# A change to a kernel

A Trainium2 kernel in raw Bass. Each change is traced through the code before it is run; then its result is given, and at the end why.

## The inputs

The reference program's inputs, by name, type and shape:

~~~text
x: float32 [16, 64, 512]
ctx_4096: float32 [16, 64, 512]
pos_BxS2: int32 [16, 64]
mask_BxSxS2_ik0: int32 [16, 64, 64]
mask_1x1xSxS2_ff0: float32 [1, 1, 64, 64]
g_xattn: float32 [2]
g_ffn: float32 [2]
L0_xattn_Wq: float32 [512, 4096]
L0_xattn_Wk: float32 [512, 1024]
L0_xattn_Wv: float32 [512, 1024]
L0_xattn_Wo: float32 [4096, 512]
L0_ffn_gate_w: float32 [16, 512]
L0_ffn_u: float32 [896, 512]
L0_ffn_g: float32 [896, 512]
L0_ffn_d: float32 [512, 896]
L1_xattn_Wq: float32 [4096, 512]
L1_xattn_Wk: float32 [1024, 512]
L1_xattn_Wv: float32 [1024, 512]
L1_xattn_Wo: float32 [512, 4096]
L1_xattn_q_norm_w: float32 [128]
L1_xattn_k_norm_w: float32 [128]
L1_ffn_A: float32 [4, 16, 512]
L1_ffn_B: float32 [4, 512, 16]
L1_ffn_Wr: float32 [4, 512]
~~~

## The kernel

This version passes the check below. Parts that the changes do not touch are left out, as marked.

~~~python
from contextlib import ExitStack
import concourse.bass as bass
import numpy as np
from concourse import mybir
P = 128
B, S, E = 16, 64, 512
T = B * S
NT = T // P
KC = E // P
H, G, D = 32, 8, 128
J = H // G
GB = 4
NB = G // GB
BW = GB * D
HALF = T // 2
PAIRS = NT // 2
JS = J * S
SC = PAIRS * JS
QB = 32
NQ = SC // QB
MAX_POS, THETA = 512, 10000.0
NX, INTER = 16, 56
FI = NX * INTER
FT = FI // P
FH = FI // 2
# ... lines 26 to 28 left out
LM = LX * LR
# ... lines 30 to 32 left out
Q_SCALE = float(1.0 / np.sqrt(D))
# ... lines 34 to 42 left out
def rope_constants():
    inv = np.float32(1.0) / np.float32(THETA) ** (np.arange(0, D, 2, dtype=np.float32) / np.float32(D))
# ... lines 45 to 47 left out
def build(nc, x, ctx_t, pos, mask0, mask1, gate_in, wq0, wq1, wk0, wk1, wv0, wv1, wo0, wo1, up_t, rglu_t, down_t,
# ... lines 49 to 62 left out
    with stack:
# ... lines 64 to 73 left out
        (cos_q, sin_q, ident, ones, gates_in, gates, eps_ln, eps_rms, zero_b, ln_buf, ln_stats_sb, ln_mv,
         ln_sd_sb, ln_rs_sb) = alloc(
            stack, ("cos_q", [P, T], F32), ("sin_q", [P, T], F32), ("ident", [P, P], F32), ("ones", [P, P], F32),
# ... lines 77 to 79 left out
        mask_i, = alloc(stack, ("mask_i", [P, 2, PAIRS, 2, QB], I32))
        mask1_sb, qk_in, qk_w, _ = alloc(stack, ("mask1_sb", [P, 2, QB], F32), ("qk_in", [P, 2], F32), ("qk_w", [P, 1], F32),
# ... lines 82 to 88 left out
        with ExitStack() as a:
            wq_raw, wq_hi, wq_lo = alloc(a, ("wq_raw", [P, KC, J * D], F32), ("wq_hi", [P, KC, J * D], FR), ("wq_lo", [P, KC, J * D], FR))
# ... lines 91 to 94 left out
        with ExitStack() as a:
            _, l_lg, l_top, l_rep, l_ex, l_sum, l_rec, l_m, mT = alloc(
                a, ("pad_lora", [P, KC, J * D], F32), ("l_lg", [P, NT, 8], F32), ("l_top", [P, NT, 8], F32), ("l_rep", [P, NT, 8], F32),
# ... lines 98 to 100 left out
        with ExitStack() as here:
# ... lines 102 to 111 left out
            with ExitStack() as a:
                rope_rows, = alloc(a, ("rope_rows", [P, NT, 2 * D], F32))
# ... lines 114 to 129 left out
        with ExitStack() as here:
# ... lines 131 to 133 left out
            pT, p_hi, p_lo, v_hi, v_lo = alloc(
                here, ("pT", [P, SC], F32), ("p_hi", [P, SC], FR), ("p_lo", [P, SC], FR), ("v_hi", [P, NT, D], FR), ("v_lo", [P, NT, D], FR))
            with ExitStack() as a:
                wo_last_b0, = alloc(a, ("wo_last_b0", [P, 2, E], FR))
            r_t, r_s, r_q, r_pad, s_sb, p_sb = alloc(
                here, ("r_t", [P, SC // 2], F32), ("r_s", [P, NQ], F32),
                ("r_q", [P, NQ], F32), ("r_pad", [P, SC // 2 - 2 * NQ], F32), ("s_sb", [P, SC], F32), ("p_sb", [P, SC], F32))
            kT, qT = alloc(here, ("kT", [P, 2, HALF], F32), ("qT", [P, 2, J, HALF], F32))
            with ExitStack() as a:
                q_t1, q_t2 = alloc(a, ("q_t1", [P, 2, HALF], F32), ("q_t2", [P, 2, HALF], F32))
            q_sq, _ = alloc(here, ("q_sq", [P, J, HALF], F32), ("pad_router", [P, 2 * KC * NX], F32))
# ... lines 145 to 161 left out
        for per_unit, names in ((1, "scored s_turned s_masked mx_part s_max s_shifted p_exp sm_part sm_all p_rec "
                                    "p_normed p_turned p_hi p_lo"),
                                (J, "q_done q_rot o_done o_hi o_lo y_done y_added")):
# ... lines 165 to 193 left out
        def ln_sd(act, c, h, parts=HALVES):
            act.wait_ge(*c("moments", parts[h][1]))
            own = slice(*parts[h])
            nc.scalar.activation(ln_sd_sb[:, own], ln_mv[:, own, 1], ACT.Sqrt, bias=eps_ln[:, 0:1]).then_inc(c["sd"], 1)
        def ln_rs(dve, c, h, parts=HALVES):
            dve.wait_ge(*c("sd", h + 1))
            own = slice(*parts[h])
            nc.vector.reciprocal(ln_rs_sb[:, own], ln_sd_sb[:, own]).then_inc(c["rs"], 1)
        def ln_rs_act(act, c, h, parts=HALVES):
            act.wait_ge(*c("moments", parts[h][1]))
            own = slice(*parts[h])
# ... lines 205 to 241 left out
        def prep_sync(sp):
            c = prep
            for k in range(KC):
                sp.dma_start(kw_raw[0][:, k, :], wv0[0, :, k, :]).then_inc(kv[f"first{k}"], 16)
                sp.dma_start(c_raw[:, k, 0:HALF], ctx_t[0, k]).then_inc(c[f"ctx{k}"], 16)
            for k in range(KC):
                sp.dma_start(c_raw[:, k, HALF:T], ctx_t[1, k]).then_inc(c[f"ctx{KC + k}"], 16)
# ... lines 249 to 253 left out
        def prep_pool(pool):
            c = prep
            nc.gpsimd.memset(ones[:, :], 1.0).then_inc(c["ones"], 1)
# ... lines 257 to 259 left out
            nc.gpsimd.memset(eps_rms[:, :], D * EPS).then_inc(c["consts"], 1)
# ... lines 261 to 269 left out
        def prep_dve(dve):
# ... lines 271 to 276 left out
            nc.vector.tensor_tensor(pos_f[:, :], pos_f[:, :], pos_t[:, :], ALU.add).then_inc(c["pos_ok"], 1)
# ... lines 278 to 281 left out
            for m in range(2 * KC):
# ... lines 283 to 290 left out
                own = slice(half * HALF, (half + 1) * HALF)
                nc.vector.tensor_tensor(cT_lo[:, k, own], c_raw[:, k, own], cT_hi[:, k, own].bitcast(F32), ALU.subtract).then_inc(c["ctx_lo"], 1)
        def prep_act(act):
# ... lines 294 to 297 left out
            for m in range(2 * KC):
# ... lines 299 to 303 left out
                own = slice(half * HALF, (half + 1) * HALF)
                if m == 0:
                    own = slice(2 * P, HALF)
                nc.scalar.activation(cT_hi[:, k, own], c_raw[:, k, own], ACT.Copy).then_inc(c["ctx_hi"], 1)
        def tables_pe(pe, h):
# ... lines 309 to 313 left out
            for kind in range(2):
                for t in range(PAIRS):
                    last = nc.tensor.transpose(ps_b[2 + kind][:, t * P:(t + 1) * P], rope_rows[:, h * PAIRS + t, kind * D:(kind + 1) * D], ident[:, :])
                last.then_inc(c["tables_t"], 1)
        def tables_act(act, h):
            for kind in range(2):
                act.wait_ge(prep["tables_t"], 2 * h + kind + 1)
                nc.scalar.activation((cos_q, sin_q)[kind][:, h * HALF:(h + 1) * HALF], ps_b[2 + kind][:, :], ACT.Copy).then_inc(prep["tables"], 1)
# ... lines 322 to 330 left out
        def kv_sync_spill(sp, n):
            c = kv
            kind, lay, cb = BLOCKS[n]
            own = slice(cb * GB, (cb + 1) * GB)
# ... lines 335 to 338 left out
            elif kind == "k":
                for half in range(2):
                    tok = slice(half * HALF, (half + 1) * HALF)
                    sp.wait_ge(c["k_staged1"], NT * cb + PAIRS * (half + 1))
                    sp.dma_start(kT_dram[1, own, :, tok].rearrange("g p t -> p g t"), kT_st[:, :, tok]).then_inc(c["k_spilled"], 16)
            else:
# ... lines 345 to 347 left out
                for st, dr in ((vs_hi, v_hi_dram), (vs_lo, v_lo_dram)):
                    for g in range(GB):
                        sp.dma_start(dr[lay, cb * GB + g, :, :].rearrange("p (i d) -> p i d", d=D), st[:, :, g * D:(g + 1) * D].bitcast(F32)).then_inc(c["v_spilled"], 16)
        LATE_PARTS = ((0, 4), (4, 6), (6, NT - 1), (NT - 1, NT))
        LATE_SPILLS = 16 * 2 * NT
        def kv_sync_late(sp, part):
# ... lines 354 to 359 left out
            for i in range(i0, i1):
                for st, dr in ((vs_hi, v_hi_dram), (vs_lo, v_lo_dram)):
                    sp.dma_start(dr[lay, cb * GB:(cb + 1) * GB, :, i * D:(i + 1) * D].rearrange("g p d -> p g d"),
                                 st[:, i, :].bitcast(F32).rearrange("p (g d) -> p g d", d=D)).then_inc(c["v_late"], 16)
        def kv_sync(sp):
            for n in range(len(BLOCKS)):
# ... lines 366 to 368 left out
                elif n % 2 == 0:
# ... lines 370 to 380 left out
        def kv_keys_t(pe, cb, i):
# ... lines 382 to 385 left out
            for g in range(GB):
                last = nc.tensor.transpose(ps_b[2 + i % 2][:, g * P:(g + 1) * P], k_t1[:, i % 2, g * D:(g + 1) * D], ident[:, :])
# ... lines 388 to 400 left out
        def kv_late_tile(pe, i):
# ... lines 402 to 405 left out
            elif i < 6:
# ... lines 407 to 410 left out
        def kv_pe(pe):
            c = kv
            pe.wait_ge(prep["ones"], 1)
            for n in range(WARM):
                nc.tensor.matmul(ps_b[2][:, 0:P], ones[:, :], ones[:, :], start=True, stop=True)
            for k in range(KC):
                parts = (("hi", "hi"), ("hi", "lo"), ("lo", "hi"))
                for ctx_part, w_part in parts:
# ... lines 419 to 421 left out
                    elif w_part == "lo":
# ... lines 423 to 434 left out
            for n in range(LATE):
# ... lines 436 to 438 left out
                for i in range(NT) if n else range(4, NT):
# ... lines 440 to 442 left out
                    elif i >= 4:
                        kv_consumed(pe, n, i - 4)
                    elif n == 1:
# ... lines 446 to 449 left out
                    if (kind, lay) == ("k", 0):
                        g, half = divmod(i, 2)
                        own, col = slice(half * HALF, (half + 1) * HALF), slice(g * D, (g + 1) * D)
# ... lines 453 to 487 left out
        def kv_act(act):
# ... lines 489 to 496 left out
            def key_norm(cb, n, i):
# ... lines 498 to 502 left out
                nc.scalar.activation(k_ss[:, 1, :], k_ss[:, 0, :], ACT.Sqrt, bias=eps_ln[:, 0:1], scale=1.0 / D).then_inc(c["k_rms"], 1)
# ... lines 504 to 530 left out
        def kv_pool(pool):
# ... lines 532 to 537 left out
            for n in range(LATE):
                kind, lay, cb = BLOCKS[n]
                if (kind, lay) == ("k", 0):
                    for i in range(NT):
# ... lines 542 to 545 left out
                        nc.gpsimd.tensor_tensor(kT_st[:, g, half * HALF:(half + 1) * HALF], k_t1[:, i % 2, :], k_t2[:, i % 2, :],
                                                ALU.add).then_inc(c["k_staged0"], 1)
# ... lines 548 to 554 left out
        def kv_dve(dve):
            c = kv
            half_d = D // 2
            def rotate_key(cb, n, i):
                half = i % 2
                tok = slice(half * HALF, (half + 1) * HALF)
# ... lines 561 to 566 left out
                nc.vector.tensor_tensor(k_t1[:, i % 2, :], bank[:, :], cos_q[:, tok], ALU.mult).then_inc(c["k_cos"], 1)
                nc.vector.tensor_tensor(k_t2[0:half_d, i % 2, :], bank[half_d:D, :], sin_q[half_d:D, tok], ALU.mult).then_inc(c["k_cos"], 1)
                nc.vector.tensor_tensor(k_t2[half_d:D, i % 2, :], bank[0:half_d, :], sin_q[0:half_d, tok], ALU.mult).then_inc(c["k_read0"], 1)
            def normed_key(cb, n, i):
                dve.wait_ge(c["k_sq"], NT * cb + i + 1)
                nc.vector.tensor_reduce(k_ss[:, 0, :], k_sq[:, :].rearrange("p (g d) -> p g d", g=GB), AX, ALU.add).then_inc(c["k_ssq"], 1)
# ... lines 573 to 579 left out
                nc.vector.tensor_tensor(k_t1[:, i % 2, :].rearrange("p (g d) -> p g d", g=GB), kv_banks[i % 4].rearrange("p (g d) -> p g d", g=GB),
                                        wide(k_ss[:, 2, :], D), ALU.mult).then_inc(c["k_done1"], 1)
            for n in range(LATE):
# ... lines 583 to 585 left out
                for i in range(NT):
                    if kind == "v":
                        kv_values_lo(dve, n, i)
                    elif lay == 0:
# ... lines 590 to 610 left out
        def att_wq_high(act, lay, g, j):
# ... lines 612 to 615 left out
            nc.scalar.activation(wq_hi[:, :, j * D:(j + 1) * D], wq_raw[:, :, j * D:(j + 1) * D], ACT.Copy).then_inc(c["wq_hi"], 1)
        def att_wq_low(pool, lay, g, j):
            c = att[lay]
            pool.wait_ge(*c("wq_hi", 4 * g + j + 1))
            nc.gpsimd.tensor_tensor(wq_lo[:, :, j * D:(j + 1) * D], wq_raw[:, :, j * D:(j + 1) * D],
                                    wq_hi[:, :, j * D:(j + 1) * D].bitcast(F32), ALU.subtract).then_inc(c["wq_lo"], 1)
# ... lines 622 to 636 left out
        def att_mask(eng, lay, u, h):
# ... lines 638 to 648 left out
            eng.tensor_tensor(sc, sc, m, ALU.add).then_inc(c["s_masked"], 1)
        def att_shift(eng, lay, u):
            c = att[lay]
            eng.wait_ge(*c("s_max", u + 1))
            sc = s_sb.rearrange("p (n k) -> p n k", k=QB)
            eng.tensor_tensor(sc, sc, wide(mx_c[:, :], QB), ALU.subtract).then_inc(c["s_shifted"], 1)
        def att_normalise(eng, lay, u):
            c = att[lay]
            eng.wait_ge(*c("p_rec", u + 1))
            pr = p_sb.rearrange("p (n k) -> p n k", k=QB)
            eng.tensor_tensor(pr, pr, wide(p_rec[:, :], QB), ALU.mult).then_inc(c["p_normed"], 1)
# ... lines 660 to 663 left out
        def att_sync(sp, lay):
# ... lines 665 to 667 left out
            def load_k(g, h):
                sp.dma_start(kT[:, h, :], kT_dram[lay, g, :, h * HALF:(h + 1) * HALF]).then_inc(c[f"k_in{h}"], 16)
            def load_v(g):
                sp.dma_start(v_hi[:, :, :].bitcast(F32), v_hi_dram[lay, g].rearrange("p (i d) -> p i d", d=D)).then_inc(c["v_in"], 16)
                sp.dma_start(v_lo[:, :, :].bitcast(F32), v_lo_dram[lay, g].rearrange("p (i d) -> p i d", d=D)).then_inc(c["v_in"], 16)
# ... lines 673 to 699 left out
                att_wq_split(sp, lay, 1)
                att_load_wq(sp, lay, 1)
            sp.wait_ge(*c("scored", 1))
            load_k(1, 0)
            att_wq_split(sp, lay, 2)
            att_load_wq(sp, lay, 2)
            def steady(g, wq, k):
                wo_split(g)
                load_wo(g)
                sp.wait_ge(*c("scored", 2 * g))
                load_k(g, 1)
                if k:
                    sp.wait_ge(*c("scored", 2 * g + 1))
                    load_k(g + 1, 0)
                sp.wait_ge(*c("o_done", 8 * g))
                load_v(g)
                if wq:
                    att_wq_split(sp, lay, g + 2)
                    att_load_wq(sp, lay, g + 2)
            for g in range(1, G - 2):
                steady(g, True, True)
            steady(G - 2, False, True)
            steady(G - 1, False, False)
        LN_BESIDE = {0: (), 1: (0, 1), 2: (2, 3), 3: ()}
        def att_steps(eng, step):
            step(0, 0, True, False, False, False)
            step(0, 1, True, True, False, True)
            step(1, 0, True, True, True, False)
            step(1, 1, True, True, True, True)
            with eng.Fori(2, G - 1) as g:
                step(g, 0, True, True, True, False)
                step(g, 1, True, True, True, True)
            step(G - 1, 0, True, True, True, False)
            step(G - 1, 1, True, True, True, False)
        def wo_parts(lay, g, j):
            if not (isinstance(g, int) and g == G - 1):
                return wo_hi[:, j, :], wo_lo[:, j, :]
            hi = wo_last_a[:, j, :] if j < 2 else (wo_last_b0, wo_last_b1)[lay][:, j - 2, :]
            return hi, wo_last_lo[:, j, :]
        def query_bank(lay, h, j):
            return ps_q[(h + 1 + j) % 2 if lay else j % 2]
        def out_bank(u, t):
            late = isinstance(u, int) and u in (2 * G - 3, 2 * G - 2) and t == PAIRS - 1
# ... lines 743 to 748 stand in the diff
                u = 2 * g + h
                n = 4 * u + j
                if h == 0:
                    pe.wait_ge(*c("wq_hi", 4 * g + j + 1))
                    pe.wait_ge(*c("wq_lo", 4 * g + j + 1))
                if lay == 0:
                    if isinstance(g, int) and n < 2:
# ... lines 756 to 772 stand in the diff
                for k in range(4):
                    last = nc.tensor.matmul(sums_bank(h)[k * QB:(k + 1) * QB, :], ones[:, 0:QB], squares[:, k], start=True, stop=True)
# ... lines 775 to 780 stand in the diff
                elif lay:
                    pe.wait_ge(*lns[2]("lo", NT))
                for t in range(PAIRS):
                    for par in range(2):
                        b = (2 * t + par) * S
                        last = nc.tensor.matmul(ps_s[par * S:(par + 1) * S, t * JS:(t + 1) * JS], kT[:, h, b:b + S], qT[:, h, :, b:b + S],
                                                start=True, stop=True)
                last.then_inc(c["scored"], 1)
            def values(u, h, g):
                pe.wait_ge(*c("p_hi", u + 1))
                pe.wait_ge(*c("p_lo", u + 1))
                pe.wait_ge(*c("v_in", 32 * (g + 1)))
                closing = isinstance(u, int) and u >= 2 * G - 2
                if isinstance(u, int) and u == 0:
                    if lay == 0:
                        pe.wait_ge(kv["v_lo"], 2 * NT * NB)
                    else:
                        pe.wait_ge(lora["a_mean"], 1)
                elif not closing:
                    pe.wait_ge(*c("y_added", 4 * u))
                for half in range(2):
                    if closing:
                        pe.wait_ge(*c("y_added", 4 * u - 2 + half if u < 2 * G - 1 else 4 * u - 3 + 2 * half))
                    for tt in range(2):
                        t = 2 * half + tt
                        cols = slice(t * JS, (t + 1) * JS)
                        for n, (v_part, p_part) in enumerate(((v_hi, p_hi), (v_hi, p_lo), (v_lo, p_hi))):
                            for par in range(2):
                                rows = slice(par * S, (par + 1) * S)
                                last = nc.tensor.matmul(ps_b[2 * half + par][:, tt * JS:(tt + 1) * JS], v_part[rows, h * PAIRS + t, :],
                                                        p_part[rows, cols], start=n == 0, stop=n == 2)
                                if tt == 1 and n == 2:
                                    last.then_inc(c["o_done"], 1)
            def project_out(u, h, g, t):
                if t % 2 == 0:
                    pe.wait_ge(*c("o_hi", 4 * u + t + 2))
                    pe.wait_ge(*c("o_lo", 4 * u + t + 2))
                if t == 0 and h == 0:
                    pe.wait_ge(*c("wo_hi", 4 * g + 4))
                    pe.wait_ge(*c("wo_lo", 4 * g + 4))
                for j in range(J):
                    hi, lo = wo_parts(lay, g, j)
                    last = three(out_bank(u, t)[:, :], o_hi[:, t, j, :], o_lo[:, t, j, :], hi, lo, j == 0, j == J - 1)
                last.then_inc(c["y_done"], 1)
            def step(g, h, do_project, do_score, do_finish, next_wq):
                us, up = 2 * g + h - 1, 2 * g + h - 2
                if before_closing(lay, g, h):
                    return
                if lay == 0 and isinstance(g, int) and (g, h) == (0, 0):
                    kv_late_tile(pe, 0)
                    kv_late_tile(pe, 1)
                    kv_keys_t(pe, NB - 1, NT - 1)
                    project(0, 0, 0)
                    project(0, 0, 1)
                    kv_late_tile(pe, 2)
                    project(0, 0, 2)
                    project(0, 0, 3)
                    kv_late_tile(pe, 3)
                    kv_late_tile(pe, 4)
                    return
                if first_scores(lay, g, h):
                    score(0, 0, 0)
                    project(0, 1, 0)
                    kv_late_tile(pe, 5)
                    project(0, 1, 1)
                    kv_late_tile(pe, 6)
                    kv_late_tile(pe, 7)
                    project(0, 1, 2)
                    project(0, 1, 3)
                    return
                if lay == 0 and isinstance(g, int) and (g, h) == (1, 0):
                    project(1, 0, 0)
                    project(1, 0, 1)
                    score(1, 1, 0)
                    values(0, 0, 0)
                    project(1, 0, 2)
                    project(1, 0, 3)
                    for t in range(PAIRS):
                        project_out(0, 0, 0, t)
                    return
# ... lines 861 to 869 stand in the diff
                if do_project:
                    project(g, h, 0)
                if do_score and lay == 0:
                    score(us, 1 - h, g if h else g - 1)
                    if do_finish and values_ahead(lay, g, h):
                        values(up, h, g - 1)
                if do_project:
                    project(g, h, 1)
                    if at_first:
                        ln_turn(pe, lns[2], PAIRS)
                        ln_turn(pe, lns[2], PAIRS + 1)
                    project(g, h, 2)
                    if at_first:
                        ln_turn(pe, lns[2], PAIRS + 2)
                        ln_turn(pe, lns[2], PAIRS + 3)
                if do_finish and not values_ahead(lay, g, h):
                    values(up, h, g - 1)
                if do_project:
                    project(g, h, 3)
                for t in range(PAIRS):
                    if second_first_scores(lay, g, h) and t == 1:
                        lora_mean_pe(pe, False)
                        square_sums(us + 1, 1)
                    if do_finish:
                        project_out(up, h, g - 1, t)
                    if lay == 0 and last_group(g, h) and t == 2:
                        score(2 * G - 2, 0, G - 1)
            if lay == 0:
                pe.wait_ge(*lns[0]("lo", NT))
            else:
                pe.wait_ge(*lns[2]("lo", PAIRS))
# ... lines 901 to 908 stand in the diff
            values(last - 2, 1, G - 2)
            project(G - 1, 1, 3)
            project_out(last - 2, 1, G - 2, 0)
            if lay:
                square_sums(last, 1)
                score(last, 1, G - 1)
                project_out(last - 2, 1, G - 2, 1)
            else:
                project_out(last - 2, 1, G - 2, 1)
                score(last, 1, G - 1)
            project_out(last - 2, 1, G - 2, 2)
            for n in range(2):
                if n and lay:
                    lora_turn(pe, 0)
                values(last - 1 + n, n, G - 1)
                project_out(last - 2 + n, 1 - n, G - 2 + n, PAIRS - 1)
                for t in range(PAIRS if n else PAIRS - 1):
                    project_out(last - 1 + n, n, G - 1, t)
                    for i in LN_BESIDE[t] if n and lay == 0 else ():
                        ln_turn(pe, lns[1], i)
                    beside(n, t)
        def att_act(act, lay, beside):
            c = att[lay]
            def wo_high(g, j):
                act.wait_ge(*c("wo_in", 16 * (g + 1)))
                if not (isinstance(g, int) and g in (0, G - 1)):
                    act.wait_ge(*c("y_done", 8 * g))
                nc.scalar.activation(wo_parts(lay, g, j)[0], wo_raw[:, j, :], ACT.Copy).then_inc(c["wo_hi"], 1)
            def queries(u, h, j):
                act.wait_ge(*c("q_done", 4 * u + j + 1))
                if j == 0 and not (isinstance(u, int) and u == 0):
                    act.wait_ge(*c("ssq", u))
                bank = query_bank(lay, h, j)
                nc.scalar.activation(q_sq[:, j, :], bank[:, :], ACT.Square).then_inc(c["q_sq"], 1)
                nc.scalar.activation(qT[:, h, j, :], bank[:, :], ACT.Copy, scale=qk_w[:, 0:1]).then_inc(c["q_rot"], 1)
            def norms(u):
                act.wait_ge(*c("ssq_all", u + 1))
                if not (isinstance(u, int) and u == 0):
                    act.wait_ge(*c("s_scaled", u))
                nc.scalar.activation(r_q[:, :], r_s[:, :], ACT.Ln, bias=eps_rms[:, 0:1]).then_inc(c["r_ln"], 1)
                act.wait_ge(*c("r_ln", u + 1))
                nc.scalar.activation(r_q[:, :], r_q[:, :], ACT.Exp, bias=zero_b[:, 0:1], scale=-0.5).then_inc(c["r_q"], 1)
            def last_sums(u):
                act.wait_ge(*c("ssq_t", u + 1))
                sums_of = r_t.rearrange("p (n q) -> p n q", q=QB)
                for k in range(4):
                    for qh in range(2):
                        src = 2 * (k // 2) + qh
                        last = nc.scalar.activation(r_s[k * QB:(k + 1) * QB, qh * NQ // 2:(qh + 1) * NQ // 2],
                                                    sums_of[src * QB:(src + 1) * QB, :, 0], ACT.Copy)
# ... lines 959 to 981 left out
            def step(g, h, do_project, do_score, do_finish, next_wq):
                uq, us, up = 2 * g + h, 2 * g + h - 1, 2 * g + h - 2
# ... lines 984 to 1009 left out
                query_ahead = do_score and do_project and lay and h == 0 and not (isinstance(g, int) and g == 1)
                if query_ahead:
                    queries(uq, 0, 0)
                if do_score and lay:
                    norms(us)
                for j in range(J):
# ... lines 1016 to 1024 left out
                    if do_project and lay:
                        if not (query_ahead and j == 0) and not (isinstance(g, int) and (g, h, j) == (1, 0, 0)):
                            queries(uq, h, j)
# ... lines 1028 to 1051 left out
                if second_first_scores(lay, g, h):
                    lora_mean_act(act)
                    queries(uq + 1, 0, 0)
# ... lines 1055 to 1080 left out
        def att_pool(pool, lay):
# ... lines 1082 to 1086 left out
            def rotate(u, h, j):
# ... lines 1088 to 1090 left out
                nc.gpsimd.tensor_tensor(qT[:, h, j, :], q_t1[:, j % 2, :], q_t2[:, j % 2, :], ALU.add).then_inc(c["q_rot"], 1)
            def step(g, h, do_project, do_score, do_finish, next_wq):
                uq, us = 2 * g + h, 2 * g + h - 1
                def added(j):
                    if do_project and lay == 0:
                        rotate(uq, h, j)
# ... lines 1097 to 1156 left out
                split((), (1,))
                if lay and do_score and not before_closing(lay, g, h):
                    att_shift(pool, lay, us)
                added(3)
                split((), (2,))
                if do_score:
                    att_normalise(pool, lay, us)
                split((), (3,))
                if last_group(g, h):
                    wo_low(G - 1, 0)
                    wo_low(G - 1, 1)
                if do_score and lay == 0 and not before_closing(lay, g, h):
                    att_probs_low(pool, lay, us)
            if lay:
                pool.wait_ge(*c("mask_in", 16))
            att_steps(pool, step)
            if lay:
                lora_pool(pool)
            else:
                for t in range(PAIRS - 1):
                    if t == 2:
                        pool.wait_ge(*c("s_shifted", 2 * G))
                    pool.wait_ge(*c("y_added", 4 * (2 * G - 3) + t + 1))
                    nc.gpsimd.tensor_tensor(x_sb[:, PAIRS + t, :], x_sb[:, PAIRS + t, :], wo_raw[:, t, :], ALU.add).then_inc(c["x_part"], 1)
                pool.wait_ge(*c("p_lo", 2 * G))
        def att_dve(dve, lay, beside):
            c = att[lay]
            def rotate(u, h, j):
                n = 4 * u + j
                dve.wait_ge(*c("q_done", n + 1))
                if not (isinstance(u, int) and n < 2):
                    dve.wait_ge(*c("q_rot", n - 1))
                elif n == 0:
                    dve.wait_ge(kv["k_t"], NT * NB)
                tok = slice(h * HALF, (h + 1) * HALF)
                half = D // 2
                nc.vector.tensor_tensor(q_t1[:, j % 2, :], ps_q[j % 2][:, :], cos_q[:, tok], ALU.mult).then_inc(c["q_cos"], 1)
                nc.vector.tensor_tensor(q_t2[0:half, j % 2, :], ps_q[j % 2][half:D, :], sin_q[half:D, tok], ALU.mult).then_inc(c["q_cos"], 1)
                nc.vector.tensor_tensor(q_t2[half:D, j % 2, :], ps_q[j % 2][0:half, :], sin_q[0:half, tok], ALU.mult).then_inc(c["q_read"], 1)
            def turn_scores(u, h):
                dve.wait_ge(*c("scored", u + 1))
                nc.vector.transpose(s_sb[:, :], ps_s[:, :]).then_inc(c["s_turned"], 1)
                if lay == 0 and not (isinstance(u, int) and u == 2 * G - 1):
# ... lines 1200 to 1206 stand in the diff
                if not (isinstance(u, int) and u == 0):
                    dve.wait_ge(*c("r_ln", u))
                sums_of = r_t.rearrange("p (n q) -> p n q", q=QB)
                for k in range(4):
                    for qh in range(2):
# ... lines 1212 to 1218 stand in the diff
                sc = s_sb.rearrange("p (n a k) -> p n a k", a=2, k=QB)
                factors = r_q.rearrange("p (a n) -> p n a", a=2).unsqueeze(3).to_broadcast([P, NQ // 2, 2, QB])
                nc.vector.tensor_tensor(sc, sc, factors, ALU.mult).then_inc(c["s_scaled"], 1)
            def with_other(dst, src, op):
                for k in range(4):
                    own, other = slice(k * QB, (k + 1) * QB), slice((k ^ 1) * QB, ((k ^ 1) + 1) * QB)
                    last = nc.vector.tensor_tensor(dst[own, :], src[own, :], src[other, :], op)
                return last
            def maxima(u):
                dve.wait_ge(*c("s_masked", u + 1))
                nc.vector.tensor_reduce(mx_a[:, :], s_sb.rearrange("p (n k) -> p n k", k=QB), AX, ALU.max).then_inc(c["mx_part"], 1)
                dve.wait_ge(*c("mx_part", u + 1))
                with_other(mx_c, mx_a, ALU.max).then_inc(c["s_max"], 1)
            def sums(u):
                dve.wait_ge(*c("p_exp", u + 1))
                nc.vector.tensor_reduce(sm_a[:, :], p_sb.rearrange("p (n k) -> p n k", k=QB), AX, ALU.add).then_inc(c["sm_part"], 1)
                dve.wait_ge(*c("sm_part", u + 1))
                with_other(sm_c, sm_a, ALU.add).then_inc(c["sm_all"], 1)
                dve.wait_ge(*c("sm_all", u + 1))
                nc.vector.reciprocal(p_rec[:, :], sm_c[:, :]).then_inc(c["p_rec"], 1)
            def turn_probs(u):
                dve.wait_ge(*c("p_normed", u + 1))
                if lay == 0 and isinstance(u, int) and u == 0:
                    dve.wait_ge(kv["v_late"], LATE_SPILLS)
                nc.vector.transpose(pT[:, :], p_sb[:, :]).then_inc(c["p_turned"], 1)
            def out_low(u, n):
                half, par = divmod(n, 2)
                dve.wait_ge(*c("o_hi", 4 * u + n + 1))
                part = (slice(None), slice(2 * half, 2 * half + 2), slice(None), slice(par * S, (par + 1) * S))
                nc.vector.tensor_tensor(o_lo[part], ps_b[n].rearrange("p (t j q) -> p t j q", t=2, j=J),
                                        o_hi[part].bitcast(F32), ALU.subtract).then_inc(c["o_lo"], 1)
            def add_output(u, h, t):
                n = 4 * u + t
                dve.wait_ge(*c("y_done", n + 1))
                if not (isinstance(u, int) and u == 0):
                    dve.wait_ge(*c("y_added", 4 * u if not (isinstance(u, int) and u == 2 * G - 2) else 4 * u - 4))
                i = h * PAIRS + t
                if lay == 0 and isinstance(u, int) and u == 2 * G - 1 and t < PAIRS - 1:
                    dve.wait_ge(c["x_part"], t + 1)
                nc.vector.scalar_tensor_tensor(x_sb[:, i, :], out_bank(u, t)[:, :], gates[:, lay:lay + 1], x_sb[:, i, :],
                                               ALU.mult, ALU.add).then_inc(c["y_added"], 1)
            def step(g, h, do_project, do_score, do_finish, next_wq):
                uq, us, up = 2 * g + h, 2 * g + h - 1, 2 * g + h - 2
                if before_closing(lay, g, h):
                    return
                def rotated(j):
                    if do_project and lay == 0:
                        rotate(uq, h, j)
# ... lines 1267 to 1295 left out
                    return
                if lay == 0 and isinstance(g, int) and (g, h) == (0, 0):
                    kv_values_lo(dve, LATE, 0)
                    kv_values_lo(dve, LATE, 1)
                    rotated(0)
                    rotated(1)
                    kv_values_lo(dve, LATE, 2)
                    rotated(2)
                    rotated(3)
                    kv_values_lo(dve, LATE, 3)
                    kv_values_lo(dve, LATE, 4)
                    return
                if lay == 0 and isinstance(g, int) and (g, h) == (1, 0):
                    rotated(0)
                    att_probs_low(dve, lay, up)
                    rotated(1)
                    turn_scores(us, 1 - h)
                    out_low(up, 0)
                    out_low(up, 1)
                    maxima(us)
                    rotated(2)
                    out_low(up, 2)
                    out_low(up, 3)
                    sums(us)
                    rotated(3)
                    turn_probs(us)
                    for t in range(PAIRS):
                        end(t)
                    return
                rotated(0)
                if do_score:
                    if lay and not (isinstance(g, int) and (g, h) == (1, 0)):
                        turn_sums(us, 1 - h)
                    turn_scores(us, 1 - h)
                    if lay:
                        scale_scores(us)
                if do_finish:
                    out_low(up, 0)
                    out_low(up, 1)
                rotated(1)
                if do_score:
                    maxima(us)
                rotated(2)
                if do_finish:
# ... lines 1340 to 1349 stand in the diff
                if lay == 0 and last_group(g, h):
                    turn_scores(2 * G - 2, 0)
                if lay == 0 and last_group(g, h):
                    maxima(2 * G - 2)
                else:
                    end(3)
                if do_score and lay:
                    att_probs_low(dve, lay, us)
            if lay:
                dve.wait_ge(*c("qk_in", 16))
                nc.vector.tensor_tensor(qk_w[:, :], qk_in[:, 0:1], qk_in[:, 1:2], ALU.mult).then_inc(c["qk_w"], 1)
                ln_stat(dve, lns[2], NT - 1, lambda i: (moe["x_added"], i + 1))
                ln_rs(dve, lns[2], 1)
                ln_second(dve, lns[2])
            att_steps(dve, step)
            last, ln = 2 * G - 1, lns[2 * lay + 1]
            added = lambda i: c("y_added", 2 * (G - 1) * PAIRS + i + 1)
            if lay:
                turn_sums(last - 1, 0)
                turn_scores(last - 1, 0)
                scale_scores(last - 1)
            else:
                rotate(last, 1, 0)
                add_output(last - 3, 0, 3)
                rotate(last, 1, 1)
                sums(last - 1)
            if lay:
                maxima(last - 1)
            out_low(last - 2, 0)
            out_low(last - 2, 1)
            if lay:
                out_low(last - 2, 2)
                out_low(last - 2, 3)
                sums(last - 1)
                add_output(last - 2, 1, 0)
                turn_sums(last, 1)
                turn_probs(last - 1)
                turn_scores(last, 1)
                scale_scores(last)
                att_probs_low(dve, lay, last - 1)
            else:
                rotate(last, 1, 2)
                rotate(last, 1, 3)
# ... lines 1393 to 1451 left out
        def last_hidden(hT, n0, n1):
            return hT[:, n0 // 4, HALF + n0 % 4 * P:HALF + (n0 % 4 + n1 - n0) * P].rearrange("p (n t) -> p n t", t=P)
# ... lines 1454 to 1457 left out
        def split_parts(m):
# ... lines 1459 to 1462 left out
            own = slice(n * P, (n + 1) * P)
            if w == "g":
                own = slice(NX + n * P if n else 0, NX + (n + 1) * P)
# ... lines 1466 to 1491 left out
        def moe_pe(pe):
            c = moe
            def up(i, r, half, between=None):
# ... lines 1495 to 1498 left out
                for bank, hi, lo, name in ((ps_q[half], gT_hi, gT_lo, "g_done"), (ps_b[half], uT_hi, uT_lo, "u_done")):
# ... lines 1500 to 1503 left out
                    elif name == "g_done" and half == 0:
                        pe.wait_ge(c["x_lg"], i)
                    cols = slice(half * FH, (half + 1) * FH) if name == "u_done" else slice(half * (NX + FH), NX + (half + 1) * FH)
                    for k in range(KC):
                        tok = slice(i * P, (i + 1) * P)
                        last = three(bank[:, 0:cols.stop - cols.start], hT_hi[:, k, tok], hT_lo[:, k, tok], hi[:, k, cols], lo[:, k, cols], k == 0, k == KC - 1)
# ... lines 1510 to 1570 left out
        def moe_act(act):
# ... lines 1572 to 1580 left out
            def silu(i, half):
# ... lines 1582 to 1584 left out
                own = slice(NX, NX + FH) if half == 0 else slice(0, FH)
# ... lines 1586 to 1655 left out
        def moe_dve(dve):
            c = moe
            def route(i, r):
# ... lines 1659 to 1663 left out
                nc.vector.scalar_tensor_tensor(x_mid[:, r:r + 1], x_top[:, r, 0:1], x_top[:, r, 1:2], half_less[:, 0:1], ALU.add, ALU.mult).then_inc(c["x_mid"], 1)
# ... lines 1665 to 1671 left out
                nc.vector.scalar_tensor_tensor(x_w[:, r, :], x_th[:, r, :], 1.0, x_at[:, r, :], ALU.add, ALU.mult).then_inc(c["x_w"], 1)
# ... lines 1673 to 1686 left out
            def add_output(i, r):
                dve.wait_ge(c["down"], i + 1)
                xi = x_sb[:, bass.ds(i, 1), :].rearrange("p o e -> p (o e)")
                nc.vector.scalar_tensor_tensor(xi, ps_b[2 + r][:, :], gates[:, 2:3], xi, ALU.mult, ALU.add).then_inc(c["x_added"], 1)
# ... lines 1691 to 1751 left out
        def lora_mean_pe(pe, first):
# ... lines 1753 to 1755 left out
            for k in range(2) if first else range(2, KC):
                last = nc.tensor.matmul(ps_b[0][:, 0:LN], ones[:, :], a_raw[:, k, :], start=k == 0, stop=k == KC - 1)
# ... lines 1758 to 1762 left out
        def lora_center(pool):
            pool.wait_ge(lora["a_mean"], 1)
            nc.gpsimd.tensor_tensor(a_raw[:, :, :], a_raw[:, :, :], a_mean[:, :].unsqueeze(1).to_broadcast([P, KC, LN]), ALU.add).then_inc(lora["a_c"], 1)
# ... lines 1766 to 1804 left out
        def add_attention(dve, i):
# ... lines 1806 to 1809 left out
            nc.vector.scalar_tensor_tensor(x_sb[:, i, :], ps_b[t][:, :], gates[:, 1:2], x_sb[:, i, :],
                                           ALU.mult, ALU.add).then_inc(att[1]["y_added"], 1)
        def lora_pool(pool):
# ... lines 1813 to 1816 left out
            for t in range(1, PAIRS - 1):
                pool.wait_ge(*att[1]("y_added", 4 * (2 * G - 3) + t + 1))
                nc.gpsimd.tensor_tensor(x_sb[:, PAIRS + t, :], x_sb[:, PAIRS + t, :], wo_raw[:, t, :], ALU.add).then_inc(att[1]["x_part"], 1)
        def lora_pe(pe):
# ... lines 1821 to 1828 left out
            def deltas(h):
                pe.wait_ge(c["m_T"], h + 1)
                for pair in range(2):
# ... lines 1832 to 1834 left out
                    for part in range(2):
                        rows = slice(part * LM, (part + 1) * LM)
                        nc.tensor.matmul(delta_bank(i + part)[:, :], mT[rows, i // 2, :], b_raw[rows, :], start=i + part > 0,
# ... lines 1838 to 1844 left out
        def lora_act(act):
            c = lora
            def exponentials(h):
                act.wait_ge(c["l_sh"], h + 1)
                own = slice(h * PAIRS, (h + 1) * PAIRS)
# ... lines 1850 to 1869 left out
        def lora_dve(dve):
            c = lora
            def route(h):
                own, tiles, done = slice(h * PAIRS, (h + 1) * PAIRS), range(h * PAIRS, (h + 1) * PAIRS), ROUTE_STEPS * h
# ... lines 1874 to 1892 left out
                nc.vector.tensor_reduce(l_sum[:, own], l_ex[:, own, :], AX, ALU.add).then_inc(c["route"], 1)
# ... lines 1894 to 1901 left out
            def add_output(i):
                dve.wait_ge(c["delta"], i + 1)
                nc.vector.tensor_tensor(x_sb[:, i, :], delta_bank(i)[:, :], x_sb[:, i, :], ALU.add).then_inc(c["x_added"], 1)
            def route_last():
                own, tiles, done = slice(PAIRS, NT), range(PAIRS, NT), ROUTE_STEPS
# ... lines 1907 to 1914 left out
                nc.vector.tensor_tensor(l_sum[:, own], l_rep[:, own, 0], l_rep[:, own, 1], ALU.add).then_inc(c["route"], 1)
                nc.vector.tensor_copy(l_top[:, own, 0:2], l_rep[:, own, 0:2]).then_inc(c["route"], 1)
                dve.wait_ge(c["route"], done + 6)
                nc.vector.scalar_tensor_tensor(l_ex[:, own, :], wide(l_sum[:, own], LX), -0.5, l_lg[:, own, 0:LX], ALU.mult, ALU.add).then_inc(c["l_sh"], 1)
# ... lines 1919 to 1926 left out
                nc.vector.scalar_tensor_tensor(l_ex[:, own, :], l_ex[:, own, :], 1.0, l_lg[:, own, 0:LX], ALU.add, ALU.mult).then_inc(c["route"], 1)
# ... lines 1928 to 1974 left out
def groups_in(w):
    return np.ascontiguousarray(w.reshape(KC, P, G, J * D).transpose(2, 1, 0, 3))
# ... lines 1977 to 1984 left out
def laid_out(i):
    mask0 = i["mask_BxSxS2_ik0"].reshape(2, PAIRS, 2, 2, QB, 2, QB).transpose(2, 5, 4, 0, 1, 3, 6).reshape(P, 2, PAIRS, 2, QB)
    mask1 = i["mask_1x1xSxS2_ff0"].reshape(2, QB, 2, QB).transpose(2, 1, 0, 3).reshape(S, 2, QB)
    ctx = i["ctx_4096"].reshape(T, E).T.reshape(KC, P, 2, HALF).transpose(2, 0, 1, 3)
# ... lines 1989 to 2013 left out
~~~

## The check

Each version is built for the chip and then run in the instruction-level simulator with its race detector on. The run must end, and the outputs must be finite and agree with the reference within bounds. A version can fail by a data race, a semaphore race, a deadlock, NaN or inf, wrong values, a read of memory that it has not written, or a refusal by the build. The simulator fills memory that was never written with NaN and refuses most reads of bytes that still belong to an earlier tile.

## Change 1, to the kernel above

~~~diff
--- before.py
+++ after.py
@@ -743,6 +743,10 @@
             return ps_q[u % 2] if late else ps_b[t]
         def sums_bank(h):
             return ps_q[(h + 1) % 2]
+        def folded(u):
+            return not (isinstance(u, int) and u in (0, 1, 2 * G - 1))
+        def fold_part(r):
+            return slice(r * D // 2, (r + 1) * D // 2), slice(r * HALF // 2, (r + 1) * HALF // 2)
         def att_pe(pe, lay, beside):
             c = att[lay]
             def project(g, h, j):
@@ -756,17 +760,26 @@
                         kv_consumed(pe, LATE, n)
                     else:
                         pe.wait_ge(*c("q_read", n - 1))
-                elif j == 1:
-                    if not (isinstance(g, int) and u == 0):
+                else:
+                    if j < 2 and not (isinstance(g, int) and u == 0):
                         pe.wait_ge(*c("ssq_t", u))
-                elif not (isinstance(g, int) and n == 0):
-                    pe.wait_ge(*c("q_rot", n if j == 0 else n - 1))
+                    if j != 1 and not (isinstance(g, int) and n == 0):
+                        pe.wait_ge(*c("q_rot", n if j == 0 else n - 1))
                 bank = query_bank(lay, h, j)
                 for k in range(KC):
                     last = three(bank[:, :], wq_hi[:, k, j * D:(j + 1) * D], wq_lo[:, k, j * D:(j + 1) * D],
                                  hT_hi[:, k, h * HALF:(h + 1) * HALF], hT_lo[:, k, h * HALF:(h + 1) * HALF], k == 0, k == KC - 1)
                 last.then_inc(c["q_done"], 1)
             def square_sums(u, h):
+                if folded(u):
+                    halves = q_sq.rearrange("p j (t c q) -> p c t j q", t=PAIRS, c=4)
+                    for k in range(4):
+                        for r in range(2):
+                            rows, cols = fold_part(r)
+                            last = nc.tensor.matmul(sums_bank(h + r)[k * QB:(k + 1) * QB, cols], ones[rows, 0:QB],
+                                                    halves[rows, k, r * PAIRS // 2:(r + 1) * PAIRS // 2], start=True, stop=True)
+                    last.then_inc(c["ssq"], 1)
+                    return
                 pe.wait_ge(*c("q_sq", 4 * u + 4))
                 pe.wait_ge(*c("q_rot", 4 * u + 3))
                 squares = q_sq.rearrange("p j (t c q) -> p c t j q", t=PAIRS, c=4)
@@ -775,6 +788,8 @@
                 last.then_inc(c["ssq"], 1)
             def score(u, h, g):
                 pe.wait_ge(*c("q_rot", 4 * u + 4))
+                if lay and folded(u):
+                    pe.wait_ge(*c("q_fold", 2 * u + 2))
                 pe.wait_ge(*c(f"k_in{h}", 16 * (g + 1)))
                 if not (isinstance(u, int) and u == 0):
                     pe.wait_ge(*c("s_turned", u))
@@ -861,9 +876,11 @@
                 if second_first_scores(lay, g, h):
                     lora_mean_pe(pe, True)
                 if do_score and lay:
-                    if not (isinstance(g, int) and (g, h) == (1, 0)):
+                    if not folded(us) and not (isinstance(g, int) and (g, h) == (1, 0)):
                         square_sums(us, 1 - h)
                     score(us, 1 - h, g if h else g - 1)
+                    if folded(us):
+                        square_sums(us, 1 - h)
                     if do_finish and values_ahead(lay, g, h):
                         values(up, h, g - 1)
                 at_first = lay and isinstance(g, int) and (g, h) == (0, 0)
@@ -901,8 +918,8 @@
             att_steps(pe, step)
             last = 2 * G - 1
             if lay:
+                score(last - 1, 0, G - 1)
                 square_sums(last - 1, 0)
-                score(last - 1, 0, G - 1)
             project(G - 1, 1, 0)
             project(G - 1, 1, 1)
             project(G - 1, 1, 2)
@@ -1200,7 +1217,12 @@
                     att_mask(dve, lay, u, h)
             def turn_sums(u, h):
                 dve.wait_ge(*c("ssq", u + 1))
-                nc.vector.transpose(r_t[:, :], sums_bank(h)[:, :]).then_inc(c["ssq_t"], 1)
+                if folded(u):
+                    early, late = fold_part(0)[1], fold_part(1)[1]
+                    nc.vector.transpose(r_t[:, early], sums_bank(h)[:, early])
+                    nc.vector.transpose(r_t[:, late], sums_bank(h + 1)[:, late]).then_inc(c["ssq_t"], 1)
+                else:
+                    nc.vector.transpose(r_t[:, :], sums_bank(h)[:, :]).then_inc(c["ssq_t"], 1)
                 if isinstance(u, int) and u == 2 * G - 1:
                     return
                 dve.wait_ge(*c("ssq_t", u + 1))
@@ -1212,7 +1234,15 @@
                         src = 2 * (k // 2) + qh
                         last = nc.vector.tensor_copy(r_s[k * QB:(k + 1) * QB, qh * NQ // 2:(qh + 1) * NQ // 2],
                                                      sums_of[src * QB:(src + 1) * QB, :, 0])
+                        if not folded(u) and (k, qh) == (0, 0):
+                            last.then_inc(c["q_fold"], 2)
                 last.then_inc(c["ssq_all"], 1)
+            def fold_squares(u, r):
+                own, tok = fold_part(r)
+                other = fold_part(1 - r)[0]
+                dve.wait_ge(*c("q_sq", 4 * u + 4))
+                nc.vector.tensor_tensor(q_sq[own, :, tok], q_sq[own, :, tok], q_sq[other, :, tok], ALU.add).then_inc(c["q_fold"], 1)
+                dve.wait_ge(*c("q_fold", 2 * u + 1 + r))
             def scale_scores(u):
                 dve.wait_ge(*c("r_q", u + 1))
                 dve.wait_ge(*c("s_turned", u + 1))
@@ -1340,10 +1370,14 @@
                     out_low(up, 2)
                     out_low(up, 3)
                 rotated(3)
+                if lay and do_project and folded(uq):
+                    fold_squares(uq, 0)
                 end(0)
                 if do_score:
                     sums(us)
                 end(1)
+                if lay and do_project and folded(uq):
+                    fold_squares(uq, 1)
                 end(2)
                 if do_score:
                     turn_probs(us)
~~~

### Trace

1. The hunks, in order.
 - `folded(u)` is false for u = 0, 1, 15 and true otherwise, register expressions included. `fold_part(r)` gives partitions 64r..64r+63 and columns 256r..256r+255.
 - `project`, layer 1: j = 0 now also waits `ssq_t`; the `q_rot` condition is restated.
 - `square_sums`: a folded path with eight 64-row matmuls into both `ps_q` banks and no waits of its own.
 - `score`: a new wait on `q_fold` at 2u+2.
 - PE `step` and the PE tail: `square_sums` moves after `score` for folded units.
 - `turn_sums`: two half-width transposes; the unfolded units 0 and 1 add 2 to `q_fold`.
 - `fold_squares` is new on DVE, writing `q_sq` in place and incrementing `q_fold`.
 - DVE `step`: two fold calls.

2. Shapes: HALF = 512, PAIRS = 4, J = 4, QB = 32. `halves` is [p, c, t, j, q] with q = 512/16 = 32. `halves[rows, k, 2r:2r+2]` is [64, 2, 4, 32], 256 columns, and `cols` is 256 wide. The old output column was t*128 + j*32 + q; r = 1 starts at t = 2, column 256. Tokens of t = 0, 1 are 0..255, the very `tok` of fold 0. Numbers: fold 0 leaves x[d]+x[d+64] in partitions 0..63 for tokens 0..255; fold 1 leaves it in 64..127 for 256..511. `ones[rows, 0:QB]` then sums each fold over 64 partitions, which is the full sum over D = 128. The layout and value agree.

3. Are the folds legal? The two inputs are both F32 in SBUF and start at partitions 0 and 64. The Trainium skill's VectorE page says such an instruction can hang with a later one that has no wait between. Here `dve.wait_ge(*c("q_fold", 2 * u + 1 + r))` directly follows and waits on the fold itself. That page also names a back-end refusal for differing start partitions, but `with_other` in the passing kernel issues `src[own]` with `src[other]`, partitions 0 and 32, so this build takes the form. Output equals input 0 exactly. Fold 1 touches other columns than fold 0, so neither reads the other's result.

4. `q_fold` counts. Is 2u+1+r reached exactly? `turn_sums(0)` adds 2, giving 2. `turn_sums(1)` adds 2, giving 4; its call site is left out, but `scale_scores(1)` in step (1,0) needs `r_q` 2, hence `ssq_all` 2, hence that call, before the folds. Step (1,0) has uq = 2: fold 0 gives 5 and waits 5, fold 1 gives 6 and waits 6; `score(2)` waits 6. Middle, g = 4, h = 1: uq = 9, waits 19 and 20; `score(9)` waits 20. Last, step (7,0): uq = 14, waits 29 and 30; the tail `score(14)` waits 30. For u = 15 `turn_sums` returns before the copies, so nothing is added and nobody waits. All increments come from DVE alone, so no other increment can meet a wait. The increment of 2 on a compute instruction is unlike the printed ones of 1; the skill's overview says compute semaphores go by 1, yet no printed line shows a larger one refused. This stays a small doubt. The creation of `c["q_fold"]` is left out.

5. Is `q_sq` ordered? ACT writes j = 0..3, each incrementing `q_sq`; the fold waits 4u+4. PE reads after `score`'s `q_fold` 2u+2, on the same in-order queue. ACT's next overwrite is `queries(u+1, h, 0)`, which waits `ssq` u+1, carried by the last of the eight matmuls. The TensorE page of the skill says matmuls complete in program order across row tiles, so that one increment covers the r = 0 ones too.

6. The banks: h = 0 writes r = 0 to `ps_q[1]` and r = 1 to `ps_q[0]`. Two row tiles of one tiling mode writing one bank and quadrant with no wait or drain between would collide, but within a unit each row tile keeps its own bank, and the four k go to distinct quadrants, so each `start=True` clears only its own bank and quadrant. Does ACT still read query data there? The removed waits were `q_sq` 4u+4 and `q_rot` 4u+3; `score` now waits `q_rot` 4u+4 first and `q_fold` implies `q_sq`. Both banks are free.

7. After the sums, who overwrites them? `project(uq, 0)` writes `ps_q[(h+1)%2]`, and j = 1 writes the other. Both now wait `ssq_t` at uq, i.e. `turn_sums(us)`. For u = 2 that is 2; for u = 15 it is 15. The first transpose has no increment; `ssq_t` rides on the second, and `with_other` relies on the same DVE order with its four operations. The 32-by-32 block transpose over columns 0..255 and 256..511 equals the whole one. j = 2 and 3 keep `q_rot` n-1, j = 0 keeps `q_rot` n. For u = 0, j = 0 skips both waits as before. Layer 0 stays in its own branch.

8. Deadlock: can `project(uq, 0)` waiting on `ssq_t` close a cycle with `queries(uq, 0, 0)` ahead of `norms`? DVE reaches `turn_sums(us)` after `att_probs_low(us-1)`, which presumably needs ACT's `p_hi` (its body is left out). Were `p_hi(us-1)` after that query, a cycle would exist. But `norms(us)` already needed `turn_sums(us)`, so `p_hi(us-1)` lies before `norms(us)`, and only the query stands between `query_ahead` and `norms` in print. So it lies earlier, and the suspicion closes.

9. Does fold 0 stall? It needs ACT's four queries, hence `project` 0..3 on PE. `project(3)` waits `q_rot` for j = 1 only, and PE issues all four before `project_out`. DVE has already issued `out_low`, `maxima` and the transposes ACT needs; only `sums`, `end` and `turn_probs` follow. A cycle would need ACT to wait for `p_turned` before query 3; the surrounding ACT lines are left out and the printed ones show none. Fold 1 follows `end(1)`, whose `y_done` comes from PE's same step before PE reaches `score(uq)`. At the tail, `score(14)` precedes `square_sums(14)`, and DVE's `turn_sums(14)` comes first there too: no circle.

10. Weighing: data order, counts, layout and banks all close. The riskiest new access is the pair of sums written to both `ps_q` banks, closed by `pe.wait_ge(*c("q_rot", 4 * u + 4))` before and by the `ssq_t` wait on j < 2 after. Residual doubts are the increment of 2, the semaphore's creation and the hidden ACT order. The forecast is a pass.

Verdict before the run: it passes the check (chance of passing: 80 in 100).

### Result

The version passed the check. It also gave the right result on a Trainium2 chip.

## Why change 1 passed

A near version failed with a data race:

~~~text
RaceCondition: Single-core race (core 0)
READ(q_sq) without proper synchronization with prior op WRITE(q_sq) which is DVE instruction #886, but this READ is only synchronized with DVE instructions through #883.
Prior Instruction I-8034 : DVE TensorTensor wait:S[att_q_sq]>=4 out=[dt.float32@q_sq_set:[[2048, 64], [512, 4], [1, 256]]] in=[dt.float32@q_sq_set:[[2048, 64], [512, 4], [1, 256]], dt.float32@q_sq_set+131072:[[2048, 64], [512, 4], [1, 256]]] op=AluOpType.add  update:S[att_q_fold]++1
[cut]
~~~

From that version to this one:

~~~diff
--- before.py
+++ after.py
@@ -1371,5 +1371,5 @@
                     out_low(up, 3)
                 rotated(3)
-                if lay and do_project:
+                if lay and do_project and folded(uq):
                     fold_squares(uq, 0)
                 end(0)
@@ -1377,5 +1377,5 @@
                     sums(us)
                 end(1)
-                if lay and do_project:
+                if lay and do_project and folded(uq):
                     fold_squares(uq, 1)
                 end(2)
~~~

The easiest break was folding a unit whose squares PE still sums the unfolded way. For u = 0, 1 and 15 `square_sums` waits only on `q_sq` 4u+4 and `q_rot` 4u+3, and no `q_fold` wait stands in `score` either, since that one is under `if lay and folded(u)`. Nothing therefore orders a fold before those reads. The line that keeps it right is `if lay and do_project and folded(uq):` at both calls of `fold_squares`.

The near version had `if lay and do_project:`. Its message names a DVE TensorTensor add writing `q_sq`, with `wait:S[att_q_sq]>=4`. Since the wait is 4u+4, this is u = 0. The output is 64 partitions by 4 queries by 256 columns with no offset and the other input lies 131072 further, so it is fold r = 0. The READ is synchronised only through DVE #883, short of #886; its instruction is not printed, likely PE's unfolded matmul in `square_sums(0, 0)`.

For folded units PE passes `c("q_fold", 2 * u + 2)` in `score` before `square_sums`, so both folds are finished. The rule, from the code and the message: an in-place rewrite may run only for units where the reader waits for it or it waits for the reader.

The trace in hindsight. The forecast was right. Step 5 decided it: `q_fold` 2u+2 in `score` orders the folds before PE's sums. Step 5 followed folded units only, and step 4 met u = 0, 1 and 15 only through the counts of `turn_sums`; no step asked what keeps u = 0 from being folded, which is the near version's fault. Step 9 is false in "only `sums`, `end` and `turn_probs` follow": after fold 0, the second `fold_squares` and `att_probs_low(dve, lay, us)` follow too. The other counts stand on recount: 5 and 6, 19 and 20, 29 and 30. The result settles the doubts on the increment of 2 and on the creation of `c["q_fold"]`. Steps 8 and 9 rested on left-out ACT lines, step 4 on a left-out call of `turn_sums(1)`; the run ended, so no deadlock arose there.

To carry over. When a change adds an in-place rewrite for some loop units only, check that the call is guarded by the same condition as the reader's new wait, especially for the first units that keep the old path.
